# A change to a kernel

A Trainium2 kernel in Tile for eight cores. Each change is traced through the code before it is run; then its result is given, and at the end why.

## The reference

~~~python
import numpy as np
import jax
import jax.numpy as jnp
def _softmax(x, axis=-1):
    return jax.nn.softmax(x, axis=axis)
def _gelu(x):
    return jax.nn.gelu(x, approximate=True)
def _silu(x):
    return jax.nn.silu(x)
def _sigmoid(x):
    return jax.nn.sigmoid(x)
def _layernorm(x, axis=-1, eps=1e-05):
    m = jnp.mean(x, axis=axis, keepdims=True)
    v = jnp.var(x, axis=axis, keepdims=True)
    return (x - m) / jnp.sqrt(v + eps)
def _scatter_add(tgt, idx, src, axis=0):
    return tgt.at[idx].add(src)
def _segment_sum(src, seg, n):
    return jax.ops.segment_sum(src, seg, n)
kernel_name = 'mk_seq_preln_d1_jaxref_r8_c0f5d7'
def setup_float32(seed: int=0):
    np.random.seed(seed)
    _w = jnp.asarray
    def _L0_attn_setup():
        import jax, jax.numpy as jnp
        import numpy as np
        EPS = 1e-08
        def log_g(x):
            return jnp.where(x >= 0, jnp.log(jax.nn.relu(x) + 0.5 + EPS), -jax.nn.softplus(-x) + EPS)
        key = jax.random.key(0)
        k_x, k_w = jax.random.split(key)
        B, S, D, H = (8, 512, 128, 128)
        x_t = jax.random.normal(k_x, (B, S, D), dtype=jnp.float32)
        std = np.sqrt(2.0 / (5.0 * (3 * H)))
        W = jax.random.normal(k_w, (3 * H, D), dtype=jnp.float32) * std
        return {'x_t': x_t, 'W': W}
    _L0_attn_in = _L0_attn_setup()
    def _L0_ffn_setup():
        import jax, jax.numpy as jnp
        import numpy as np
        B, S, D, E, F = (2, 256, 128, 8, 512)
        key = jax.random.key(0)
        k1, k2, k3, k4 = jax.random.split(key, 4)
        x = jax.random.normal(k1, (B, S, D), dtype=jnp.float32)
        gate_w = jax.random.normal(k2, (E, D), dtype=jnp.float32) * 0.02
        w1 = jax.random.normal(k3, (E, D, F), dtype=jnp.float32) * 0.02
        w2 = jax.random.normal(k4, (E, F, D), dtype=jnp.float32) * 0.02
        return {'x': x, 'gate_w': gate_w, 'w1': w1, 'w2': w2}
    _L0_ffn_in = _L0_ffn_setup()
    _d = {'L0_attn_x_t': _L0_attn_in['x_t'], 'L0_attn_W': _L0_attn_in['W'], 'L0_ffn_gate_w': _L0_ffn_in['gate_w'], 'L0_ffn_w1': _L0_ffn_in['w1'], 'L0_ffn_w2': _L0_ffn_in['w2']}
    _x0 = _d['L0_attn_x_t']
    _d['L0_attn_x_t'] = jax.random.normal(jax.random.fold_in(jax.random.key(0), 1), (16, 256, 128), dtype=_x0.dtype)
    del _x0
    return _d
def reference_float32(L0_attn_x_t, L0_attn_W, L0_ffn_gate_w, L0_ffn_w1, L0_ffn_w2):
    def _L0_attn_ref(x_t, W):
        import jax, jax.numpy as jnp
        import numpy as np
        EPS = 1e-08
        def log_g(x):
            return jnp.where(x >= 0, jnp.log(jax.nn.relu(x) + 0.5 + EPS), -jax.nn.softplus(-x) + EPS)
        H = W.shape[0] // 3
        gates = jnp.einsum('bsd,hd->bsh', x_t, W)
        f_gate = gates[..., :H]
        i_gate = gates[..., H:2 * H]
        hidden = gates[..., 2 * H:]
        diff = jax.nn.softplus(-f_gate) - jax.nn.softplus(-i_gate)
        log_f = -jax.nn.softplus(diff)
        log_i = -jax.nn.softplus(-diff)
        log_tilde_h = log_g(hidden)
        log_values = log_i + log_tilde_h
        log_coeffs = log_f
        a_star = jnp.cumsum(log_coeffs + EPS, axis=1)
        log_h0_plus_b_star = jax.lax.cumlogsumexp(log_values - a_star, axis=1)
        h_t = jnp.exp(a_star + log_h0_plus_b_star)
        return h_t
    def _L0_ffn_ref(x, gate_w, w1, w2):
        import jax, jax.numpy as jnp
        import numpy as np
        B, S, D, E, F = (2, 256, 128, 8, 512)
        b, s, d = x.shape
        n_experts = w1.shape[0]
        tokens = x.reshape(-1, d)
        logits = tokens @ gate_w.T
        expert_ids = jnp.argmax(logits, axis=-1)
        dispatch = jax.nn.one_hot(expert_ids, n_experts, dtype=tokens.dtype)
        h = jnp.einsum('td,edf->etf', tokens, w1)
        h = jax.nn.gelu(h, approximate=False)
        out_e = jnp.einsum('etf,efd->etd', h, w2)
        out = jnp.einsum('etd,te->td', out_e, dispatch)
        return out.reshape(b, s, d)
    x = L0_attn_x_t
    x = x + _L0_attn_ref(_layernorm(x, axis=-1), L0_attn_W)
    x = x + _L0_ffn_ref(_layernorm(x, axis=-1), L0_ffn_gate_w, L0_ffn_w1, L0_ffn_w2)
    return x
_drawn_inputs = setup_float32
def setup_float32(seed=0):
    import zlib
    import numpy as np
    out = dict(_drawn_inputs(seed))
    spreads = {}
    factors = {}
    for name, (base, spread) in spreads.items():
        noise = np.random.default_rng([zlib.crc32(name.encode()), seed]).standard_normal(out[name].shape)
        drawn = base * np.exp(spread * noise) if base else spread * noise
        out[name] = jnp.asarray(drawn.astype(out[name].dtype))
    for name, factor in factors.items():
        out[name] = (out[name] * factor).astype(out[name].dtype)
    return out
def setup_inputs():
    return {k: jnp.asarray(v).astype(jnp.bfloat16) for k, v in setup_float32(0).items()}
def reference(**inputs):
    out = reference_float32(**{k: v.astype(jnp.float32) for k, v in inputs.items()})
    return jax.tree.map(lambda v: v.astype(jnp.bfloat16), out)
~~~

## The kernel

This version passes the check below.

~~~python
import concourse.bass as bass
from concourse import mybir
from concourse.libnrt import PhysicalAddress
from concourse.replica_groups import get_dma_mask_from_physical, logical_to_physical_core_id
AF = mybir.ActivationFunctionType
OP = mybir.AluOpType
AX = mybir.AxisListType
BF = mybir.dt.bfloat16
F16 = mybir.dt.float16
F32 = mybir.dt.float32
U32 = mybir.dt.uint32
I32 = mybir.dt.int32
ET = mybir.EngineType
B, S, D, E, F = 16, 256, 128, 8, 512
T = 4
C = 64
NS = E * C
NX = D + E + 1
LN_EPS = 1e-05
EPS = 1e-08
def mask_to_root(arm, r):
    base = arm.logical - arm.logical % 8
    node = arm.node_id_4
    return get_dma_mask_from_physical(logical_to_physical_core_id(base + r, node), logical_to_physical_core_id(base, node))
def input_shard_spec():
    return {"L0_attn_x_t": (("core_a", "core_b", "hbm"), None, None)}
def kernel(tc, ins, outs):
    nc = tc.nc
    out = outs[0]
    x_in = ins["L0_attn_x_t"]
    w_in = ins["L0_attn_W"]
    gw_in = ins["L0_ffn_gate_w"]
    w1_in = ins["L0_ffn_w1"]
    w2_in = ins["L0_ffn_w2"]
    with (
        tc.sbuf_pool(name="const", bufs=1) as cp,
        tc.sbuf_pool(name="work", bufs=8) as wp,
        tc.tile_pool(name="psa", bufs=3, space=bass.MemoryType.PSUM) as psa,
        tc.tile_pool(name="psb", bufs=2, space=bass.MemoryType.PSUM) as psb,
        tc.tile_pool(name="psr", bufs=1, space=bass.MemoryType.PSUM) as psr,
        tc.tile_pool(name="psx", bufs=2, space=bass.MemoryType.PSUM) as psx,
    ):
        x = cp.tile([128, 2, 2, D], BF, name="x")
        gw = cp.tile([E, D], BF, name="gw")
        xv = x_in[:, :, :].rearrange("b (p j) d -> b p j d", j=2)
        nc.sync.dma_start(out=x[:, 0], in_=xv[0])
        nc.scalar.dma_start(out=x[:, 1], in_=xv[1])
        wT = cp.tile([128, 3, 128], BF, name="wT")
        nc.sync.dma_start_transpose(out=wT[:].rearrange("d c p -> d (c p)"), in_=w_in[:, :])
        nc.sync.dma_start(out=gw[:], in_=gw_in[:, :])
        w1 = cp.tile([128, E, F], BF, name="w1")
        w2 = cp.tile([128, E, 4, D], BF, name="w2")
        for e in range(0, E, 4):
            nc.sync.dma_start(out=w1[:, e : e + 4], in_=w1_in[e : e + 4, :, :].rearrange("e d f -> d e f"))
            nc.sync.dma_start(out=w2[:, e : e + 4], in_=w2_in[e : e + 4, :, :].rearrange("e (p c) d -> p e c d", c=4))
        eps = cp.tile([128, 1], F32, name="eps")
        mhalf = cp.tile([128, 2], F32, name="mhalf")
        onesb = cp.tile([128, 128], BF, name="onesb")
        many = cp.tile([128, 128], BF, name="many")
        ident = cp.tile([128, 128], BF, name="ident")
        identh = cp.tile([128, 128], F16, name="identh")
        aug = cp.tile([128, 2, NX], F32, name="aug")
        tri = cp.tile([128, 128], BF, name="tri")
        iota8 = cp.tile([128, 2, E], F32, name="iota8")
        base = cp.tile([1, 2, E], BF, name="base")
        iotas = cp.tile([128, NS], F16, name="iotas")
        iotap = cp.tile([128, 4], F32, name="iotap")
        every = [cp.tile([128, 8, 2, D], BF, name=f"every{b}") for b in range(2)]
        nc.vector.memset(onesb[:], 1.0)
        nc.vector.memset(eps[:], LN_EPS)
        nc.vector.memset(many[:], 128.0)
        nc.vector.memset(mhalf[:], -0.5)
        for i in range(2):
            nc.vector.memset(aug[:, i, D + E : NX], (-1.0 if i == 0 else 1.0) / D)
        nc.gpsimd.affine_select(out=ident[:], in_=onesb[:], compare_op=OP.is_equal, fill=0.0, base=0,
                                pattern=[[-1, 128]], channel_multiplier=1)
        nc.gpsimd.affine_select(out=tri[:], in_=onesb[:], compare_op=OP.is_gt, fill=0.0, base=0,
                                pattern=[[1, 128]], channel_multiplier=-1)
        nc.gpsimd.iota(iota8[:], pattern=[[0, 2], [1, E]], base=0, channel_multiplier=0, allow_small_or_imprecise_dtypes=True)
        nc.gpsimd.iota(base[:], pattern=[[0, 2], [C, E]], base=0, channel_multiplier=0, allow_small_or_imprecise_dtypes=True)
        nc.gpsimd.iota(iotas[:], pattern=[[1, NS]], base=0, channel_multiplier=0, allow_small_or_imprecise_dtypes=True)
        nc.gpsimd.iota(iotap[:], pattern=[[2 * C, 4]], base=0, channel_multiplier=1, allow_small_or_imprecise_dtypes=True)
        for b in range(2):
            nc.gpsimd.memset(every[b][:].bitcast(F32), 0.0)
        nc.gpsimd.tensor_copy(aug[:, 0, 0:D], ident[:])
        nc.gpsimd.tensor_copy(identh[:], ident[:])
        st = cp.tile([128, 4, 6], F32, name="st")
        mv = cp.tile([128, 4, 2], F32, name="mv")
        sd = cp.tile([128, 4], F32, name="sd")
        rs = cp.tile([128, 4], F32, name="rs")
        xn = cp.tile([128, 4, D], BF, name="xn")
        xnT = [cp.tile([128, S], BF, name=f"xnT{b}") for b in range(2)]
        sp = [cp.tile([128, 2, S], F32, name=f"sp{b}") for b in range(2)]
        dd = [cp.tile([128, S], F32, name=f"d{b}") for b in range(2)]
        gsum = cp.tile([E, 1], F32, name="gsum")
        gm = cp.tile([E, 1], F32, name="gm")
        gwc = cp.tile([E, D], F32, name="gwc")
        xr = cp.tile([128, 4, 128], F32, name="xr")
        fg = [cp.tile([128, S], F32, name=f"fg{b}") for b in range(2)]
        sh = [cp.tile([128, S], F32, name=f"sh{b}") for b in range(2)]
        gg = [cp.tile([128, S], F32, name=f"gg{b}") for b in range(2)]
        v = [cp.tile([128, S], F32, name=f"v{b}") for b in range(2)]
        hT = [cp.tile([128, S], F32, name=f"hT{b}") for b in range(2)]
        res = [cp.tile([128, 2, D], BF, name=f"res{b}") for b in range(2)]
        m8 = [cp.tile([128, 2, 8], F32, name=f"m8{b}") for b in range(2)]
        i8 = [cp.tile([128, 2, 8], U32, name=f"i8{b}") for b in range(2)]
        mask = [cp.tile([128, 2, E], BF, name=f"mask{b}") for b in range(2)]
        tie = [cp.tile([128, 2], BF, name=f"tie{b}") for b in range(2)]
        prod = [cp.tile([128, 2, E], F32, name=f"prod{b}") for b in range(2)]
        slot = [cp.tile([128, 2], F32, name=f"slot{b}") for b in range(2)]
        slot16 = [cp.tile([128, 2], F16, name=f"slot16{b}") for b in range(2)]
        lg = [cp.tile([128, 2, E + 1], F32, name=f"lg{b}") for b in range(2)]
        sq = cp.tile([128, D], BF, name="sq")
        ss = [cp.tile([128, 2], F32, name=f"ss{b}") for b in range(2)]
        vs = [cp.tile([128, 2], F32, name=f"vs{b}") for b in range(2)]
        rs2 = [cp.tile([128, 2], F32, name=f"rs2{b}") for b in range(2)]
        xc = [cp.tile([128, 2, D], BF, name=f"xc{b}") for b in range(2)]
        P = [cp.tile([128, 2, NS], BF, name=f"P{b}") for b in range(2)]
        xs = [[cp.tile([128, NS // n], BF, name=f"xs{b}{i}") for i in range(n)] for b, n in ((0, 2), (1, 2))]
        srow = [cp.tile([128, S], F16, name=f"srow{b}") for b in range(2)]
        PT = [[cp.tile([128, S], BF, name=f"PT{b}{q}") for q in range(4)] for b in range(2)]
        most = cp.tile([1, 1], I32, name="most")
        warm = cp.tile([128, 1], F32, name="warm")
        def stats(b):
            for j in range(2):
                nc.vector.bn_stats(st[:, 2 * b + j], x[:, b, j])
        def spread(b):
            for j in range(2):
                nc.vector.bn_aggr(mv[:, 2 * b + j], st[:, 2 * b + j])
            bs = slice(2 * b, 2 * b + 2)
            nc.scalar.activation(sd[:, bs], mv[:, bs, 1], AF.Sqrt, bias=eps[:])
        def inverse(b):
            bs = slice(2 * b, 2 * b + 2)
            nc.vector.reciprocal(rs[:, bs], sd[:, bs])
        def normed(b, j, eng, pn):
            t = 2 * b + j
            eng.tensor_scalar(xn[:, t], x[:, b, j], mv[:, t, 0:1], rs[:, t : t + 1], op0=OP.subtract, op1=OP.mult)
            nc.tensor.transpose(pn[:, j], xn[:, t], ident[:])
        def gates(b, pn):
            nc.vector.tensor_copy(xnT[b][:].rearrange("d (p j) -> d j p", j=2), pn[:])
            g = psa.tile([128, 2, S], F32, tag="pa", name="gfi")
            for c in range(2):
                nc.tensor.matmul(g[:, c], lhsT=wT[:, c], rhs=xnT[b][:], start=True, stop=True)
            nc.scalar.activation(sp[b][:], g[:], AF.Softplus, scale=-1.0)
        def drive(b, gh):
            nc.vector.scalar_tensor_tensor(gg[b][:], gh[b][:], 0.5 + EPS, sh[b][:], op0=OP.add, op1=OP.max)
        def weigh(b, eng):
            eng.scalar_tensor_tensor(v[b][:], fg[b][:], 1.0, gg[b][:], op0=OP.subtract, op1=OP.mult)
        def scan(b):
            nc.vector.tensor_tensor_scan(hT[b][:], fg[b][:], v[b][:], 0.0, op0=OP.mult, op1=OP.add)
        def add_state(b):
            for j in range(2):
                hj = hT[b][:].rearrange("d (p j) -> d j p", j=2)[:, j]
                nc.tensor.matmul(x1[b][:, j], lhsT=hj, rhs=aug[:, 1], start=False, stop=j == 1)
        def logits(b):
            nc.vector.tensor_copy(lg[b][:], x1[b][:, :, D:NX])
        def peak(b):
            for j in range(2):
                nc.vector.max(m8[b][:, j], lg[b][:, j, 0:E])
        def squares(b, j):
            nc.scalar.activation(sq[:], x1[b][:, j, 0:D], AF.Square, bias=lg[b][:, j, E : E + 1], accum_out=ss[b][:, j : j + 1])
        def variance(b, js, eng):
            eng.tensor_scalar(vs[b][:, js], ss[b][:, js], 1.0 / D, LN_EPS, op0=OP.mult, op1=OP.add)
        def rstd(b, js):
            nc.gpsimd.tensor_tensor(rs2[b][:, js], vs[b][:, js], mhalf[:, js], op=OP.pow)
        def onehot(b):
            nc.vector.tensor_tensor(mask[b][:], lg[b][:, :, 0:E], m8[b][:, :, 0:1].to_broadcast([128, 2, E]), op=OP.is_equal)
        def ties(b):
            nc.vector.tensor_tensor(tie[b][:], m8[b][:, :, 0], m8[b][:, :, 1], op=OP.is_equal)
        t = {}
        def first(b):
            pool, tag = ((psr, "pr"), (psb, "pb"))[b]
            rk = t["rk", b] = pool.tile([128, 4, E], F32, tag=tag, name="rk")
            nc.tensor.matmul(rk[:, 0:2], lhsT=onesb[0:1, :], rhs=base[:], start=True, stop=False)
        def rank(b):
            rk = t["rk", b]
            nc.tensor.matmul(rk[:, 0:2], lhsT=tri[:], rhs=mask[b][:], start=False, stop=False)
            nc.tensor.matmul(rk[:, 1], lhsT=onesb[:], rhs=mask[b][:, 0], start=False, stop=b == 0)
            if b == 1:
                for i in range(2):
                    for j in range(2):
                        nc.tensor.matmul(rk[:, 2 + i], lhsT=onesb[:], rhs=mask[i][:, j], start=False, stop=False)
                for i in range(2):
                    nc.tensor.matmul(rk[:, 2 + i, 0:2], lhsT=many[:], rhs=tie[i][:], start=False, stop=i == 1)
        def centre(b):
            for j in range(2):
                nc.scalar.activation(xc[b][:, j], x1[b][:, j, 0:D], AF.Identity, bias=lg[b][:, j, E : E + 1])
        def pick(b):
            nc.vector.tensor_tensor(prod[b][:], mask[b][:], t["rk", b][:, 0:2], op=OP.mult)
        def place(b):
            nc.vector.tensor_reduce(slot[b][:], prod[b][:], axis=AX.X, op=OP.add)
        def place16(b):
            nc.vector.tensor_copy(slot16[b][:], slot[b][:])
        def spread_slots(b):
            psl = t["psl", b] = psr.tile([128, 2, 128], F32, tag="pr", name="psl")
            for j in range(2):
                nc.tensor.matmul(psl[:, j], lhsT=slot16[b][:, j : j + 1].to_broadcast([128, 128]), rhs=identh[:], start=True, stop=True)
        def slotrow(b, eng):
            if eng is nc.scalar:
                eng.copy(srow[b][:], t["psl", b][:].rearrange("p t q -> p (t q)"))
            else:
                eng.tensor_copy(srow[b][:], t["psl", b][:].rearrange("p t q -> p (t q)"))
        def sortmat(b, j):
            nc.vector.tensor_scalar(P[b][:, j], iotas[:], slot[b][:, j : j + 1], rs2[b][:, j : j + 1], op0=OP.is_equal, op1=OP.mult)
        def gather(b, j):
            if j == 0:
                if b == 0:
                    t["xs", b] = [psa.tile([128, NS // 2], F32, tag="pa", name="pxs")[:] for _ in range(2)]
                else:
                    pxs = psb.tile([128, NS], F32, tag="pb", name="pxs")
                    t["xs", b] = [pxs[:, i * 256 : (i + 1) * 256] for i in range(2)]
                    t["xs", b, "all"] = pxs
            if b == 0:
                for i in range(2):
                    nc.tensor.matmul(t["xs", b][i], lhsT=xc[b][:, j], rhs=P[b][:, j, i * 256 : (i + 1) * 256], start=j == 0, stop=j == 1)
            else:
                nc.tensor.matmul(t["xs", b, "all"][:], lhsT=xc[b][:, j], rhs=P[b][:, j], start=j == 0, stop=j == 1)
        def sorted_rows(b, i, eng):
            if eng is nc.scalar:
                eng.copy(xs[b][i][:], t["xs", b][i])
            else:
                eng.tensor_copy(xs[b][i][:], t["xs", b][i])
        def unsortmat(b, q):
            nc.vector.tensor_scalar(PT[b][q][:], srow[b][:], iotap[:, q : q + 1], None, op0=OP.is_equal)
        def up(b, q):
            h = t["h", b, q] = psa.tile([128, 2, 4, C], F32, tag="pa", name="h")
            for k in range(2):
                e = 2 * q + k
                n = E // len(xs[b])
                for c in range(4):
                    nc.tensor.matmul(h[:, k, c], lhsT=w1[:, e, c::4], rhs=xs[b][e // n][:, (e % n) * C : (e % n + 1) * C],
                                     start=True, stop=True)
        def act(b, q):
            g = t["g", b, q] = wp.tile([128, 2, 4, C], BF, name="g")
            nc.scalar.activation(g[:], t["h", b, q][:], AF.Gelu)
        def down(b, q):
            pool, tag = ((psb, "pb"), (psb, "pb"), (psr, "pr"), (psb, "pb"))[q]
            o = t["o", b, q] = pool.tile([128, D], F32, tag=tag, name="o")
            for c in range(4):
                for k in range(2):
                    nc.tensor.matmul(o[k * C : (k + 1) * C], lhsT=t["g", b, q][:, k, c], rhs=w2[:, 2 * q + k, c], start=c == 0, stop=c == 3)
        def outb(b, q):
            ob = t["ob", b, q] = wp.tile([128, D], BF, name="ob")
            nc.vector.tensor_copy(ob[:], t["o", b, q][:])
        def back(b, q):
            for j in range(2):
                nc.tensor.matmul(x1[b][:, j, 0:D], lhsT=PT[b][q][:, j * 128 : (j + 1) * 128], rhs=t["ob", b, q][:],
                                 start=False, stop=q == 3 and j == 1, skip_group_check=True)
        def result(b, eng):
            if eng is nc.scalar:
                eng.copy(res[b][:], x1[b][:, :, 0:D])
            else:
                eng.tensor_copy(res[b][:], x1[b][:, :, 0:D])
        def largest():
            nc.vector.tensor_reduce(most[:], t["rk", 1][0:1, 2:4].rearrange("p b e -> p (b e)"), axis=AX.X, op=OP.max)
        def every_expert():
            xa = cp.tile([128, 4, D], BF, name="xa")
            xaT = cp.tile([128, 4, 128], BF, name="xaT")
            mf = cp.tile([128, 4, E], F32, name="mf")
            acc = cp.tile([128, 4, D], F32, name="acc")
            for b in range(2):
                for j in range(2):
                    u = 2 * b + j
                    nc.tensor.matmul(x1[b][:, j], lhsT=xr[:, u], rhs=aug[:, 0], start=j == 0, stop=False)
                add_state(b)
                nc.vector.tensor_copy(acc[:, 2 * b : 2 * b + 2], x1[b][:, :, 0:D])
                for j in range(2):
                    nc.vector.max_index(i8[b][:, j], m8[b][:, j], lg[b][:, j, 0:E])
                nc.vector.tensor_tensor(mf[:, 2 * b : 2 * b + 2], iota8[:], i8[b][:, :, 0:1].to_broadcast([128, 2, E]), op=OP.is_equal)
                for j in range(2):
                    u = 2 * b + j
                    nc.vector.tensor_scalar(xa[:, u], xc[b][:, j], rs2[b][:, j : j + 1], None, op0=OP.mult)
                    pa = psb.tile([128, 128], BF, tag="pb", name="pa")
                    nc.tensor.transpose(pa[:], xa[:, u], ident[:])
                    nc.vector.tensor_copy(xaT[:, u], pa[:])
            for e in range(E):
                ga = wp.tile([128, 4, 4, 128], BF, name="ga")
                for c in range(4):
                    ha = psa.tile([128, 4, 128], F32, tag="pa", name="ha")
                    nc.tensor.matmul(ha[:], lhsT=w1[:, e, c::4], rhs=xaT[:], start=True, stop=True)
                    nc.scalar.activation(ga[:, c], ha[:], AF.Gelu)
                for u in range(4):
                    oa = psb.tile([128, D], F32, tag="pb", name="oa")
                    for c in range(4):
                        nc.tensor.matmul(oa[:], lhsT=ga[:, c, u], rhs=w2[:, e, c], start=c == 0, stop=c == 3)
                    nc.vector.scalar_tensor_tensor(acc[:, u], oa[:], mf[:, u, e : e + 1], acc[:, u], op0=OP.mult, op1=OP.add)
            for b in range(2):
                nc.gpsimd.tensor_copy(res[b][:], acc[:, 2 * b : 2 * b + 2])
        def busy(n, pool=psa, tag="pa"):
            pb = pool.tile([128, 512], F32, tag=tag, name="busy")
            for _ in range(n):
                nc.tensor.matmul(pb[:], lhsT=ident[:], rhs=x[:].rearrange("p b j d -> p (b j d)"), start=True, stop=True)
        with tc.manual_schedule(engines={ET.PE, ET.Activation, ET.DVE}):
            pxr = psx.tile([128, 4, 128], BF, tag="px", name="pxr")
            for b in range(2):
                for j in range(2):
                    nc.tensor.transpose(pxr[:, 2 * b + j], x[:, b, j], ident[:])
            pn = [psb.tile([128, 2, 128], BF, tag="pb", name="pn") for b in range(2)]
            stats(0)
            spread(0)
            stats(1)
            nc.scalar.copy(xr[:], pxr[:])
            inverse(0)
            spread(1)
            normed(0, 0, nc.vector, pn[0])
            normed(0, 1, nc.vector, pn[0])
            inverse(1)
            normed(1, 0, nc.vector, pn[1])
            normed(1, 1, nc.vector, pn[1])
            gates(0, pn[0])
            gates(1, pn[1])
            nc.vector.tensor_reduce(gsum[:], gw[:], axis=AX.X, op=OP.add)
            nc.vector.tensor_scalar(gm[:], gsum[:], 1.0 / D, None, op0=OP.mult)
            nc.vector.tensor_scalar(gwc[:], gw[:], gm[:], None, op0=OP.subtract)
            gh = [psb.tile([128, S], F32, tag="pb", name="gh") for b in range(2)]
            for b in range(2):
                nc.tensor.matmul(gh[b][:], lhsT=wT[:, 2], rhs=xnT[b][:], start=True, stop=True)
            pg = psr.tile([128, E], F32, tag="pr", name="pg")
            nc.tensor.transpose(pg[:], gwc[:], aug[0:E, 0, 0:E])
            busy(1)
            nc.vector.tensor_copy(aug[:, 0, D : D + E], pg[:])
            nc.vector.tensor_scalar(aug[:, 1, 0 : D + E], aug[:, 0, 0 : D + E], -1.0, None, op0=OP.mult)
            for b in range(2):
                nc.vector.tensor_tensor(dd[b][:], sp[b][:, 0], sp[b][:, 1], op=OP.subtract)
            x1 = []
            for b in range(2):
                xl = psx.tile([128, 2, NX], F32, tag="px", name="x1")
                for j in range(2):
                    nc.tensor.matmul(xl[:, j], lhsT=xr[:, 2 * b + j], rhs=aug[:, 0], start=j == 0, stop=False)
                x1.append(xl)
            for b in range(2):
                nc.scalar.activation(sh[b][:], gh[b][:], AF.Sigmoid)
            for b in range(2):
                nc.scalar.activation(fg[b][:], dd[b][:], AF.Sigmoid, scale=-1.0)
            nc.scalar.activation(warm[:], eps[:], AF.Gelu)
            drive(0, gh)
            drive(1, gh)
            weigh(0, nc.vector)
            weigh(1, nc.vector)
            scan(0)
            scan(1)
            busy(2)
            add_state(0)
            add_state(1)
            plan = [
                (19.90, logits, 0), (20.12, peak, 0), (20.40, onehot, 0), (20.495, variance, 0, slice(0, 1), nc.vector), (20.57, logits, 1),
                (20.65, ties, 0), (20.78, peak, 1), (20.93, variance, 0, slice(1, 2), nc.vector), (21.00, pick, 0), (21.09, onehot, 1),
                (21.22, place, 0), (21.25, ties, 1), (21.50, sortmat, 0, 0), (21.83, sortmat, 0, 1), (22.20, pick, 1), (22.28, place16, 0),
                (22.41, place, 1), (22.60, sortmat, 1, 0), (22.93, sortmat, 1, 1), (23.25, place16, 1), (23.32, largest),
                (24.30, sorted_rows, 1, 0, nc.vector), (24.31, sorted_rows, 1, 1, nc.vector), (24.45, slotrow, 1, nc.vector),
                (24.50, unsortmat, 0, 0), (24.60, unsortmat, 0, 1), (24.70, unsortmat, 0, 2), (24.80, unsortmat, 0, 3),
                (25.40, outb, 0, 0), (25.50, outb, 0, 1), (25.60, outb, 0, 2), (25.65, outb, 0, 3),
                (25.70, unsortmat, 1, 0), (25.71, unsortmat, 1, 1), (25.72, unsortmat, 1, 2), (25.73, unsortmat, 1, 3),
                (27.40, result, 0, nc.vector), (27.80, outb, 1, 0), (28.00, outb, 1, 1), (28.20, outb, 1, 2), (28.40, outb, 1, 3),
                (20.13, squares, 0, 0), (20.47, squares, 0, 1), (20.82, squares, 1, 0), (21.16, squares, 1, 1), (21.51, centre, 0), (22.00, centre, 1),
                (20.60, rstd, 0, slice(0, 1)), (21.05, rstd, 0, slice(1, 2)), (21.70, variance, 1, slice(0, 2), nc.gpsimd), (21.80, rstd, 1, slice(0, 2)),
                (22.70, sorted_rows, 0, 0, nc.scalar), (22.71, sorted_rows, 0, 1, nc.scalar), (23.20, slotrow, 0, nc.scalar),
                (23.35, act, 0, 0), (23.60, act, 0, 1), (24.10, act, 0, 2), (24.95, act, 0, 3), (25.10, act, 1, 0),
                (25.20, act, 1, 1), (26.35, act, 1, 2), (26.50, act, 1, 3), (29.50, result, 1, nc.scalar),
                (20.35, first, 0), (20.36, first, 1), (20.60, rank, 0), (20.70, busy, 1), (21.29, rank, 1), (21.50, busy, 1),
                (21.90, gather, 0, 0), (22.30, gather, 0, 1), (22.65, spread_slots, 0), (22.80, busy, 1),
                (23.10, up, 0, 0), (23.40, up, 0, 1), (23.60, gather, 1, 0), (23.65, gather, 1, 1), (23.90, up, 0, 2), (24.35, spread_slots, 1),
                (24.40, up, 0, 3), (24.70, up, 1, 0), (24.90, up, 1, 1), (26.30, up, 1, 2),
                (25.30, down, 0, 0), (25.31, down, 0, 1), (25.55, down, 0, 2), (25.62, down, 0, 3), (26.40, up, 1, 3),
                (26.80, back, 0, 0), (26.90, back, 0, 1), (27.00, back, 0, 2), (27.10, back, 0, 3),
                (27.50, down, 1, 0), (27.60, down, 1, 1), (27.90, down, 1, 2), (28.10, down, 1, 3),
                (28.70, back, 1, 0), (28.80, back, 1, 1), (28.90, back, 1, 2), (29.00, back, 1, 3),
            ]
            for _, stage, *args in sorted(plan, key=lambda p: p[0]):
                stage(*args)
            n = nc.values_load(most[0:1, 0:1], engines=[ET.PE, ET.Activation, ET.DVE, ET.Pool], min_val=0, max_val=S + S * 128)
        with tc.If(n > C, preferred_fallthrough_block=False):
            every_expert()
        with tc.collective(replica_groups=[list(range(8))], shared_outs=[every[0][:], every[1][:]], sems=2) as cc:
            sems = cc.sems
            for arm in tc.SwitchCoreId([ET.Pool], n=256):
                me = arm.logical % 8
                if me == 0:
                    total = 0
                    for r in range(1, 8):
                        total += bin(mask_to_root(arm, r)).count("1")
                    cc.wait_entry_barrier(synchronizes=[every[0][:], every[1][:]])
                    for b in range(2):
                        cc.wait_inc(sems[b], total, acquire=[every[b][:]])
                else:
                    root = PhysicalAddress.from_phys(logical_to_physical_core_id(arm.logical - me, arm.node_id_4), node_id=arm.node_id_4)
                    for b in range(2):
                        cc.remote_dma(every[b][:, me], res[b][:], remote_sem=sems[b], pid=root.pnc, routing_id=root.rid,
                                      dma_engine_mask=mask_to_root(arm, me))
        ov = out[:, :, :].rearrange("(r b) (p j) d -> b p r j d", r=8, j=2)
        for b in range(2):
            eng = nc.sync if b == 0 else nc.scalar
            eng.dma_start(out=ov[b][:, 0], in_=res[b][:])
            eng.dma_start(out=ov[b][:, 1:4], in_=every[b][:, 1:4])
            eng.dma_start(out=ov[b][:, 4:8], in_=every[b][:, 4:8])
~~~

## The check

Each version is built for the chip and then run in the instruction-level simulator with its race detector on. The run must end, and the outputs must be finite and agree with the reference within bounds. A version can fail by a data race, a semaphore race, a deadlock, NaN or inf, wrong values, a read of memory that it has not written, or a refusal by the build. The simulator fills memory that was never written with NaN and refuses most reads of bytes that still belong to an earlier tile. Tile gives a tile its slot at its first write; tiles of one tag take their slots in the order in which the code first writes them, while other ready work may be reordered; a deadlock over slots is found when the kernel is built.

## Change 1, to the kernel above

~~~diff
--- before.py
+++ after.py
@@ -59,6 +59,7 @@
         many = cp.tile([128, 128], BF, name="many")
         ident = cp.tile([128, 128], BF, name="ident")
         identh = cp.tile([128, 128], F16, name="identh")
+        cent = cp.tile([128, 128], BF, name="cent")
         aug = cp.tile([128, 2, NX], F32, name="aug")
         tri = cp.tile([128, 128], BF, name="tri")
         iota8 = cp.tile([128, 2, E], F32, name="iota8")
@@ -74,6 +75,7 @@
             nc.vector.memset(aug[:, i, D + E : NX], (-1.0 if i == 0 else 1.0) / D)
         nc.gpsimd.affine_select(out=ident[:], in_=onesb[:], compare_op=OP.is_equal, fill=0.0, base=0,
                                 pattern=[[-1, 128]], channel_multiplier=1)
+        nc.gpsimd.tensor_scalar(cent[:], ident[:], 1.0 / D, None, op0=OP.subtract)
         nc.gpsimd.affine_select(out=tri[:], in_=onesb[:], compare_op=OP.is_gt, fill=0.0, base=0,
                                 pattern=[[1, 128]], channel_multiplier=-1)
         nc.gpsimd.iota(iota8[:], pattern=[[0, 2], [1, E]], base=0, channel_multiplier=0, allow_small_or_imprecise_dtypes=True)
@@ -88,7 +90,10 @@
         mv = cp.tile([128, 4, 2], F32, name="mv")
         sd = cp.tile([128, 4], F32, name="sd")
         rs = cp.tile([128, 4], F32, name="rs")
-        xn = cp.tile([128, 4, D], BF, name="xn")
+        hi = cp.tile([128, 4], BF, name="hi")
+        lo = cp.tile([128, 4], BF, name="lo")
+        xcT = [cp.tile([128, 2, 128], F32, name=f"xcT{b}") for b in range(2)]
+        xrb = cp.tile([128, 4, 128], BF, name="xrb")
         xnT = [cp.tile([128, S], BF, name=f"xnT{b}") for b in range(2)]
         sp = [cp.tile([128, 2, S], F32, name=f"sp{b}") for b in range(2)]
         dd = [cp.tile([128, S], F32, name=f"d{b}") for b in range(2)]
@@ -132,12 +137,23 @@
         def inverse(b):
             bs = slice(2 * b, 2 * b + 2)
             nc.vector.reciprocal(rs[:, bs], sd[:, bs])
-        def normed(b, j, eng, pn):
-            t = 2 * b + j
-            eng.tensor_scalar(xn[:, t], x[:, b, j], mv[:, t, 0:1], rs[:, t : t + 1], op0=OP.subtract, op1=OP.mult)
-            nc.tensor.transpose(pn[:, j], xn[:, t], ident[:])
+            with nc.allow_low_precision(reason="lo holds what hi rounds away"):
+                nc.vector.reciprocal(hi[:, bs], sd[:, bs])
+            nc.vector.tensor_tensor(lo[:, bs], rs[:, bs], hi[:, bs], op=OP.subtract)
+        def turned(b, px):
+            for j in range(2):
+                nc.tensor.transpose(px[:, j], x[:, b, j], ident[:])
+            nc.scalar.copy(xrb[:, 2 * b : 2 * b + 2], px[:])
+        def centred(b, pc):
+            nc.tensor.matmul(pc[:], lhsT=cent[:], rhs=xrb[:, 2 * b : 2 * b + 2], start=True, stop=True)
+        def spread_inverse(b, pn):
+            for part in (hi, lo):
+                for j in range(2):
+                    u = 2 * b + j
+                    nc.tensor.matmul(pn[:, j], lhsT=part[:, u : u + 1].to_broadcast([128, 128]), rhs=ident[:],
+                                     start=part is hi, stop=part is lo, skip_group_check=True)
         def gates(b, pn):
-            nc.vector.tensor_copy(xnT[b][:].rearrange("d (p j) -> d j p", j=2), pn[:])
+            nc.vector.tensor_tensor(xnT[b][:].rearrange("d (p j) -> d j p", j=2), xcT[b][:], pn[:], op=OP.mult)
             g = psa.tile([128, 2, S], F32, tag="pa", name="gfi")
             for c in range(2):
                 nc.tensor.matmul(g[:, c], lhsT=wT[:, c], rhs=xnT[b][:], start=True, stop=True)
@@ -291,22 +307,24 @@
             for _ in range(n):
                 nc.tensor.matmul(pb[:], lhsT=ident[:], rhs=x[:].rearrange("p b j d -> p (b j d)"), start=True, stop=True)
         with tc.manual_schedule(engines={ET.PE, ET.Activation, ET.DVE}):
-            pxr = psx.tile([128, 4, 128], BF, tag="px", name="pxr")
-            for b in range(2):
-                for j in range(2):
-                    nc.tensor.transpose(pxr[:, 2 * b + j], x[:, b, j], ident[:])
-            pn = [psb.tile([128, 2, 128], BF, tag="pb", name="pn") for b in range(2)]
+            px = [psx.tile([128, 2, 128], BF, tag="px", name="pxr") for b in range(2)]
+            pc = [psa.tile([128, 2, 128], F32, tag="pa", name="pc") for b in range(2)]
+            pn = [psb.tile([128, 2, 128], F32, tag="pb", name="pn") for b in range(2)]
             stats(0)
+            turned(0, px[0])
             spread(0)
             stats(1)
-            nc.scalar.copy(xr[:], pxr[:])
+            turned(1, px[1])
+            spread(1)
+            centred(0, pc[0])
             inverse(0)
-            spread(1)
-            normed(0, 0, nc.vector, pn[0])
-            normed(0, 1, nc.vector, pn[0])
+            nc.vector.tensor_copy(xcT[0][:], pc[0][:])
+            spread_inverse(0, pn[0])
+            centred(1, pc[1])
+            nc.scalar.copy(xcT[1][:], pc[1][:])
             inverse(1)
-            normed(1, 0, nc.vector, pn[1])
-            normed(1, 1, nc.vector, pn[1])
+            spread_inverse(1, pn[1])
+            nc.gpsimd.tensor_copy(xr[:], xrb[:])
             gates(0, pn[0])
             gates(1, pn[1])
             nc.vector.tensor_reduce(gsum[:], gw[:], axis=AX.X, op=OP.add)
~~~

### Trace

1. The hunks in order.
 - `cent`: new bf16 [128,128] SBUF tile.
 - One Pool `tensor_scalar` fills `cent` from `ident`.
 - `xn` goes. `hi`, `lo` (bf16 [128,4]), `xcT` (two F32 [128,2,128]) and `xrb` (bf16 [128,4,128]) arrive.
 - `normed` goes. `inverse` now also makes `hi` and `lo`; `turned`, `centred` and `spread_inverse` are new; `gates` multiplies `xcT` by `pn`.
 - Schedule head: `px` is two tiles of tag "px", `pc` is two tiles of tag "pa", and `pn` becomes F32 under tag "pb". `xr` is now filled on Pool from `xrb`.

2. `nc.gpsimd.tensor_scalar(cent[:], ident[:], 1.0 / D, None, op0=OP.subtract)`: is it legal and exact? Both operands are in SBUF, which Pool can reach. The values are 1 - 1/128 = 127/128 on the diagonal and -1/128 elsewhere. 127 needs seven bits, so bf16 holds both exactly. `ident` is written by the `affine_select` in the line above, and Tile orders the read after it.

3. SBUF growth per partition: `cent` 256 B, `xcT` 2 x 1024 B, `xrb` 1024 B, `hi` and `lo` 8 B each, less 1024 B for `xn`. That is about 2.3 KiB. The large tiles are `w1` and `w2` at 8 KiB each, `every` at 4 KiB twice and `ga` at 4 KiB in each of its 8 slots, so no limit is near.

4. `turned(0, px[0])`: two bf16 transposes put x[:,0,0] and x[:,0,1] into `px[0]`, 512 bytes of one bank. Each run has 128 two-byte elements starting on a 4-byte boundary, so the pairing of transposed elements is aligned. `nc.scalar.copy(xrb[:, 0:2], px[:])` reads them. Its output is indexed [d, j, p]. Batch 1 writes xrb[:, 2:4]. All four blocks are therefore written before `nc.gpsimd.tensor_copy(xr[:], xrb[:])` reads them. Pool reads SBUF only. The values of `xr` are the same bf16 numbers widened, as before.

5. `centred`: out[m, n] = sum over k of cent[k, m] * xrb[k, n], which is x[n, m] minus the mean of token n. The output has 256 F32 columns, 1 KiB, in one bank, with a single matmul carrying start and stop. `xcT[0]` is copied out on DVE and `xcT[1]` on ScalarE. Both operands of the matmul are bf16. The centring is sound.

6. Can the slots or the engine orders deadlock? Banks: psa 3 + psb 2 + psr 1 + psx 2 = 8.
 - Tag "px": px0, px1, then the two `x1` tiles, which wait for the ScalarE copies to `xrb`.
 - Tag "pa": pc0, pc1, gfi0 fill three slots; gfi1 waits for the copy out of pc0, which DVE issues before `gates`.
 - Tag "pb": pn0, pn1, then the `gh` tiles, which wait for the multiplies in `gates`.
 - PE order is turned 0, turned 1, centred 0, spread_inverse 0, centred 1, spread_inverse 1, gates. spread_inverse 0 needs DVE's `inverse(0)`, which needs ScalarE's Sqrt of `spread(0)`; that stands right after the first `xrb` copy.
 - `inverse(1)` needs the Sqrt of `spread(1)`, which is earlier on ScalarE than the `xcT[1]` copy.
 
 Every wait points backwards in the listed order, so no cycle forms.

7. `hi` and `lo`: `reciprocal(hi, sd)` writes bf16 inside `allow_low_precision`. `lo = rs - hi` is the rounding remainder, of relative size at most about 2^-8. Columns 2b and 2b+1 of `hi`, `lo` and `rs` are all written before `spread_inverse(b)` reads them. The broadcast `part[:, u : u + 1].to_broadcast([128, 128])` gives lhsT[k, m] = hi[k]; against `ident` the product is hi[n] on every row. The intended sum hi + lo is right arithmetically.

8. Does the accumulation in `pn[b]` survive its own start flags? `pn[b]` is [128, 2, 128] F32, 1 KiB, so columns 0-127 (j = 0) and 128-255 (j = 1) share one bank and all four quadrants. The loop has `part` outside and `j` inside, with `start=part is hi, stop=part is lo`. By hand for b = 0:
 - Trip 1, hi, j = 0, start=True: the bank's bits are cleared, columns 0-127 become hi of u = 0, and their bits are set.
 - Trip 2, hi, j = 1, start=True: the bits of the whole bank are cleared again, those of columns 0-127 included. Columns 128-255 become hi of u = 1 and only their bits are set.
 - Trip 3, lo, j = 0, start=False: the bits of columns 0-127 are clear, so the matmul overwrites. Columns 0-127 now hold lo of u = 0 alone.
 - Trip 4, lo, j = 1, start=False: the bits of columns 128-255 are set, so it adds and gives hi + lo.
 
 The PSUM page of the Trainium skill states this case: a start clears the written bits over the whole 2 KiB bank in the quadrants written, and a second open group's start makes the first group's next matmul overwrite its partial sum, with no error raised. `skip_group_check=True` is passed on these matmuls, so by its name the check on open groups is waived here.

9. Does another line restore pn[:, 0]? `gates` reads `pn` next: `nc.vector.tensor_tensor(xnT[b]..., xcT[b][:], pn[:], op=OP.mult)`. Nothing between writes it. The same happens for b = 1 in its own bank. The multiply itself is legal, with one SBUF input and one PSUM input.

10. How far does it reach? `rearrange("d (p j) -> d j p", j=2)` places j = 0 at the even tokens. For these, `xnT` is the centred x times lo, at most about 1/256 of the right size, and of either sign. So f, i and hidden gates of every even token are near zero: the sigmoids are near 0.5 and hidden contributes nothing. The true gates have a spread near sqrt(128) * sqrt(2/1920), about 0.36. The recurrence in `scan` carries the wrong even inputs into odd tokens too. The state enters x1 through `add_state`, so `h` is off by roughly a tenth or more against outputs of order 1. Expert choices may flip as well. All values stay finite: the bytes are written and `lo` is finite.

11. Remaining places. The first writes of the `pn` and `pc` tiles cover all their columns before any read, so no unwritten bytes are met. ScalarE, DVE and PE touch different live tiles and hence different banks, or follow one another by data or by the slot waits of step 6. `every_expert` still finds `xr` filled. No use of `xn` or `normed` is left.

12. Weighing: the one fault is the second start in the shared bank of `pn[b]`, certain on every schedule because PE matmuls run in program order. It produces no error and no NaN, only a normalisation factor for even tokens that has lost `hi`. No refusal, race or cycle was found ahead of it. The forecast is a run that ends with finite outputs that disagree with the reference. The remaining doubt is how wide the bounds are, and whether the group check objects to the interleaved groups despite the flag.

Verdict before the run: it gives wrong values (chance of passing: 4 in 100).

### Result

The version gave wrong values.

~~~text
AssertionError: relative error 1.014771e-01 > 2e-2
assert 0.10147714251176869 < 0.02
~~~

## Trying a fix

Step 8 found this fault: the second `start=part is hi` in the bank of `pn[b]`. Step 10 foretold an error of a tenth or more; the message gives 1.014771e-01 against 2e-2. A repair must finish each column block's sum before the next start.

~~~diff
--- before.py
+++ after.py
@@ -148,9 +148,9 @@
             nc.tensor.matmul(pc[:], lhsT=cent[:], rhs=xrb[:, 2 * b : 2 * b + 2], start=True, stop=True)
         def spread_inverse(b, pn):
-            for part in (hi, lo):
-                for j in range(2):
-                    u = 2 * b + j
+            for j in range(2):
+                u = 2 * b + j
+                for part in (hi, lo):
                     nc.tensor.matmul(pn[:, j], lhsT=part[:, u : u + 1].to_broadcast([128, 128]), rhs=ident[:],
-                                     start=part is hi, stop=part is lo, skip_group_check=True)
+                                     start=part is hi, stop=part is lo)
         def gates(b, pn):
             nc.vector.tensor_tensor(xnT[b][:].rearrange("d (p j) -> d j p", j=2), xcT[b][:], pn[:], op=OP.mult)
~~~

With `j` outside, `hi` and `lo` are summed and the group is closed before the start for `j = 1`, which clears bits but leaves the finished data of columns 0-127. The same four matmuls fill the same tile, so slots and waits do not change. The group check is active again, and no group is open at a start. The small remaining risk is a precision or race fault that the wrong values hid. Chance of passing: 92 in 100.

The patched version passed the check.

The pass confirms the cause and cures the fault; the patched version was not run on a chip. It keeps the whole change, adds no waits and restores the group check for these matmuls. "A repair must finish each column block's sum before the next start" is too strong: with the old loop order, one start in the bank, on the first `hi` matmul, would also leave right sums. The two edits ran together, so neither is proven alone. No other printed place needs this mending.

## Why change 1 failed

The deciding rule is the zero region on the Trainium skill's PSUM page, measured on trn2: a start clears the written bits, not the data, over the whole 2 KiB bank in the quadrants written. A chip would give wrong numbers too, with no error (not run). Before the change each half of `pn` was written by one transpose and nothing accumulated there, so a cleared bit cost nothing.

The trace in hindsight. The forecast was right. Step 8 decided it, and steps 9 and 10 carried it to the even tokens. The results settle both doubts left in step 12: the group check did not stop the interleaved groups with the flag set, and the bound of 2e-2 is well below the error. Recounted: 1 KiB per `pn` tile, 8 banks, 127/128, a spread of about 0.36, and about 2.3 KiB of growth all hold. One clause is false by the code: step 10 says that hidden contributes nothing, but `drive` gives `max(gh + 0.5 + EPS, sigmoid)`, which is about 0.5 when the hidden gate is zero, so an even token feeds the recurrence a wrong candidate near 0.5; the forecast does not rest on it. Step 8 read the effect of `skip_group_check=True` from its name. The failing version's run agrees with that reading but does not prove it; the patched version passed without the flag, its groups no longer interleaved. Step 10's "roughly a tenth" was an estimate that came close. No second fault was named, and the pass shows none.

To carry over. When a change splits a PSUM sum into parts and loops over column blocks inside the parts, check whether the blocks share a 2 KiB bank and quadrants. If they do, close each block's sum before the next block starts, give the start flag only to the first matmul there, or put the blocks in different banks, since a later start makes an unfinished block's next matmul overwrite.
